# A change to a kernel

A Trainium2 kernel in Tile for eight cores. Each change is traced through the code before it is run; then its result is given, and at the end why.

## The inputs

From the reference program:

~~~python
kernel_name = 'mk_perceiver_d1_seqx_r4_1b18ce'
~~~

The reference program's inputs, by name, type and shape, before any split over the cores:

~~~text
x: bfloat16 [16, 64, 256]
ctx_1024: bfloat16 [16, 1601, 256]
L0_xattn_Wq: bfloat16 [256, 256]
L0_xattn_bq: bfloat16 [256]
L0_xattn_Wk: bfloat16 [256, 256]
L0_xattn_bk: bfloat16 [256]
L0_xattn_Wv: bfloat16 [256, 256]
L0_xattn_bv: bfloat16 [256]
L0_xattn_Wo: bfloat16 [256, 256]
L0_xattn_bo: bfloat16 [256]
L0_attn_W_in: bfloat16 [1160, 256]
L0_attn_W_conv: bfloat16 [512, 1, 4]
L0_attn_b_conv: bfloat16 [512]
L0_attn_A_log: bfloat16 [8, 64, 64]
L0_attn_D: bfloat16 [8, 64]
L0_attn_dt_bias: bfloat16 [8]
L0_attn_norm_w: bfloat16 [512]
L0_attn_W_out: bfloat16 [256, 512]
L0_ffn_Ws1: bfloat16 [256, 1024]
L0_ffn_bs1: bfloat16 [1024]
L0_ffn_Ws2: bfloat16 [512, 256]
L0_ffn_bs2: bfloat16 [256]
L0_ffn_We1: bfloat16 [12, 256, 1536]
L0_ffn_be1: bfloat16 [12, 1536]
L0_ffn_We2: bfloat16 [12, 768, 256]
L0_ffn_be2: bfloat16 [12, 256]
L0_ffn_Wr: bfloat16 [256, 12]
L0_ffn_br: bfloat16 [12]
~~~

## The kernel

This version passes the check below. Parts that the changes do not touch are left out, as marked.

~~~python
from contextlib import ExitStack
import numpy as np
import concourse.bass as bass
from concourse import mybir
F32 = mybir.dt.float32
F16 = mybir.dt.float16
BF16 = mybir.dt.bfloat16
I32 = mybir.dt.int32
AF = mybir.ActivationFunctionType
ALU = mybir.AluOpType
AX = mybir.AxisListType
ENG = mybir.EngineType
SCHED = {ENG.PE, ENG.Activation, ENG.DVE, ENG.Pool}
PSUM = bass.MemoryType.PSUM
DEBUG = None
S = 1601
SPAD = 1616
# ... lines 18 to 24 stand in the diff
def _consts():
    p = np.arange(128)
    c = np.zeros((128, 96), np.float32)
    for h in range(8):
        c[:, h] = 0.25 * (p // 16 == h)
    for b in range(2):
        c[:, 8 + b] = (p // 16) % 2 == b
    for d in range(16):
        c[:, 10 + d] = p % 16 == d
    t = 4 * (p % 16) + p // 32
# ... lines 35 to 44 stand in the diff
    out = outs[0]
    I = {k.replace("L0_", ""): v for k, v in ins.items()}
    cf_np, ch_np = _consts()
    cf_d = nc.inline_tensor(cf_np)
    ch_d = nc.inline_tensor(ch_np)
    with ExitStack() as top:
        const = top.enter_context(tc.tile_pool(name="const", bufs=1))
        small = top.enter_context(tc.tile_pool(name="small", bufs=2))
        wp = top.enter_context(tc.tile_pool(name="ffnw", bufs=1))
        mp = top.enter_context(tc.tile_pool(name="mamw", bufs=1))
        x_sb = const.tile([128, 256], BF16, name="x_sb")
# ... lines 56 to 62 stand in the diff
        nc.scalar.dma_start(out=rowsQ[2:4, :], in_=I["xattn_bk"].rearrange("(c p) -> c p", p=128))
        cf = const.tile([128, 96], F32, name="cf")
        nc.scalar.dma_start(out=cf[:], in_=cf_d[:, :])
# ... lines 66 to 71 stand in the diff
        tmask = cf[:, 26:90]
        mhalf = const.tile([128, 1], F32, name="mhalf")
        nc.gpsimd.memset(mhalf[:], -0.5)
        mhalf = mhalf[:]
        identb = const.tile([128, 128], BF16, name="identb")
        nc.vector.tensor_copy(out=identb[:], in_=ident)
        rz = const.tile([128, 1032], BF16, name="rz")
        nc.gpsimd.memset(rz[:], 0.0)
        be2 = const.tile([128, 256], BF16, name="be2")
        wtT = const.tile([128, 128], F16, name="wtT")
        ast = mp.tile([128, 8, 128], BF16, name="ast")
        xE = mp.tile([128, 2, 7, 2, 16], F16, name="xE")
        cz = mp.tile([128, 64, 32], F16, name="cz")
        rowsA = const.tile([128, 128], BF16, name="rowsA")
        rowsB = const.tile([28, 128], BF16, name="rowsB")
        be1v = I["ffn_be1"].rearrange("e (c p) -> (e c) p", p=128)
        def load_w(name, shape, src, eng, pool=const, dtype=BF16):
            t = pool.tile(shape, dtype, name=name)
            eng.dma_start(out=t[:], in_=src)
            return t
        def row(name):
            return I[name].rearrange("(a n) -> a n", a=1)
        ctx_pool_cm = tc.tile_pool(name="ctxp", bufs=1)
        ctx_pool = ctx_pool_cm.__enter__()
        ctxT = [ctx_pool.tile([128, 2, SPAD], BF16, name=f"ctxT{b}") for b in range(NB)]
        wk = load_w("wk", [128, 2, 256], I["xattn_Wk"].rearrange("(c p) n -> p c n", p=128), nc.scalar)
        wv = load_w("wv", [128, 2, 256], I["xattn_Wv"].rearrange("(c p) n -> p c n", p=128), nc.scalar)
        winT = mp.tile([128, 2, 1168], BF16, name="winT")
        woutT = mp.tile([128, 4, 256], BF16, name="woutT")
        def load_ctx(b):
            for s0, s1 in ((0, 512), (512, 1600)):
                nc.sync.dma_start_transpose(out=ctxT[b][:, :, s0:s1], in_=I["ctx_1024"][b, s0:s1, :])
# ... lines 104 to 116 stand in the diff
        for g in range(4):
            nc.sync.dma_start(
                out=rz[0:1, 512 + 128 * g : 640 + 128 * g].rearrange("a (h d) -> a h d", h=8),
                in_=row("attn_b_conv").rearrange("a (h g d) -> a g h d", h=8, g=4)[:, g],
# ... lines 121 to 124 left out
        wo = load_w("wo", [128, 2, 256], I["xattn_Wo"].rearrange("(c p) n -> p c n", p=128), nc.sync)
        Dbc = mp.tile([128, 512], BF16, name="Dbc")
        nc.sync.dma_start(out=Dbc[:], in_=I["attn_D"].rearrange("(a h) d -> a (h d)", a=1).to_broadcast([128, 512]))
        nc.sync.dma_start(out=rowsA[:], in_=be1v[0:128, :])
        nc.sync.dma_start(out=rowsB[24:28, :], in_=I["attn_norm_w"].rearrange("(c p) -> c p", p=128))
        nc.sync.dma_start(out=rowsB[16:24, :], in_=I["ffn_bs1"].rearrange("(c p) -> c p", p=128))
        nc.sync.dma_start(out=rowsB[0:16, :], in_=be1v[128:144, :])
        def layernorm(x_ap, name, dtype=F16):
# ... lines 133 to 138 left out
            nc.vector.tensor_scalar(out=ve[:], in0=mv[:, 1:2], scalar1=1e-5, scalar2=None, op0=ALU.add)
            nc.gpsimd.tensor_tensor(out=rs[:], in0=ve[:], in1=mhalf, op=ALU.pow)
            xn = const.tile([128, 256], dtype, name=name)
            nc.vector.tensor_scalar(out=xn[:], in0=x_ap, scalar1=mv[:, 0:1], scalar2=rs[:], op0=ALU.subtract, op1=ALU.mult)
            return xn
        vecs = const.tile([128, 160], F32, name="vecs")
# ... lines 145 to 149 left out
        man.__enter__()
        with ExitStack() as st:
            pre = st.enter_context(tc.tile_pool(name="preps", bufs=1, space=PSUM))
            vps = pre.tile([128, 4], BF16, name="vps")
            nc.tensor.transpose(vps[:], rowsQ[:], identb[:4, :4])
            nc.scalar.copy(out=vecs[:, 156:160], in_=vps[:])
            qn = layernorm(x_sb[:], "qn")
            tp = pre.tile([128, 2, 128], F16, name="tp")
            for c in range(2):
                nc.tensor.transpose(tp[:, c, :], qn[:, c * 128 : (c + 1) * 128], ident)
            qnT = const.tile([128, 2, 128], F16, name="qnT")
            nc.vector.tensor_copy(out=qnT[:], in_=tp[:])
            qbd = [const.tile([128, 2, 512], F16, name=f"qbd{b}") for b in range(NB)]
            qpss = []
            for c in range(2):
                qps = pre.tile([128, 128], F32, name=f"qps{c}")
                qpss.append(qps)
                for ci in range(2):
                    nc.tensor.matmul(qps[:], wq[:, ci, c * 128 : (c + 1) * 128], qnT[:, ci, :], start=ci == 0, stop=ci == 1)
            qsb = const.tile([128, 2, 128], F16, name="qsb")
            for c in range(2):
                nc.vector.tensor_copy(out=qsb[:, c, :], in_=qpss[c][:, :])
            def prep_q(b):
                for c in range(2):
                    nc.vector.scalar_tensor_tensor(
                        out=qbd[b][:, c, :].rearrange("p (h l) -> p h l", h=8),
                        in0=qsb[:, c, b * 64 : (b + 1) * 64].unsqueeze(1).to_broadcast([128, 8, 64]),
                        scalar=bq[:, c : c + 1],
                        in1=bm.unsqueeze(2).to_broadcast([128, 8, 64]),
                        op0=ALU.add,
# ... lines 180 to 185 stand in the diff
        at_e = mp.tile([128, 8, 128], F16, name="at_e")
        pm = mp.tile([128, 128], F32, name="pm")
        identf = const.tile([128, 128], F32, name="identf")
        wrf = const.tile([128, 2, E], F32, name="wrf")
# ... lines 190 to 198 stand in the diff
            nc.vector.tensor_scalar(out=wof[:, c, :], in0=woutT[:, c, :], scalar1=nw[:, c : c + 1], scalar2=None, op0=ALU.mult)
        def prep_misc():
            nc.gpsimd.tensor_scalar(
                out=Dp[:].rearrange("p (g h d) -> p h g d", g=4, h=8), in0=Dbc[:].rearrange("p (h g d) -> p h g d", h=8, g=4), scalar1=0.5, scalar2=1.0, op0=ALU.mult, op1=ALU.mult
# ... lines 203 to 206 left out
        def prep_a():
# ... lines 208 to 212 left out
        nc.gpsimd.memset(cz[:], 0.0)
        nc.gpsimd.tensor_copy(out=identf[:], in_=ident)
        for g in range(4):
            for b in range(2):
                nc.sync.dma_start(
                    out=ast[32 * g + 16 * b : 32 * g + 16 * b + 16, :, 64 * b : 64 * b + 64],
                    in_=I["attn_A_log"][:, 16 * g : 16 * g + 16, :].rearrange("h d n -> d h n"),
                )
        nc.sync.dma_start(out=be2[0:E, :], in_=I["ffn_be2"][:, :])
        nc.sync.dma_start(out=be2[E : E + 1, :], in_=row("ffn_bs2"))
        wr = load_w("wr", [128, 2, E], I["ffn_Wr"].rearrange("(c p) n -> p c n", p=128), nc.sync)
        brb = load_w("brb", [128, E], row("ffn_br").to_broadcast([128, E]), nc.sync)
        ws1 = load_w("ws1", [128, 2, 1024], I["ffn_Ws1"].rearrange("(c p) n -> p c n", p=128), nc.sync, wp)
        ws2 = load_w("ws2", [128, 4, 256], I["ffn_Ws2"].rearrange("(c p) n -> p c n", p=128), nc.sync, wp)
        we1, we2 = [], []
        def load_expert(e, pool):
            we1.append(load_w(f"we1_{e}", [128, 2, 1536], I["ffn_We1"][e].rearrange("(c p) n -> p c n", p=128), nc.sync, pool))
            we2.append(load_w(f"we2_{e}", [128, 6, 256], I["ffn_We2"][e].rearrange("(c p) n -> p c n", p=128), nc.sync, pool))
# ... lines 231 to 237 stand in the diff
        steps = []
        for b in range(NB):
            for g in range(4):
                n = min(512, S - 512 * g)
                for t0 in range(0, n, 256):
                    m = min(256, n - t0)
                    steps.append((b, g, t0, (m + 127) // 128, min(128, m), n))
        def attention(sbig, safe):
            with ExitStack() as st:
                sfx = "s" if safe else "f"
                sp = st.enter_context(tc.tile_pool(name="sps" + sfx, bufs=2, space=PSUM))
                kp = st.enter_context(tc.tile_pool(name="kps" + sfx, bufs=1, space=PSUM))
# ... lines 250 to 264 stand in the diff
                        nc.vector.tensor_scalar(out=kt[:, c, :n], in0=kps[:, :n], scalar1=bk[:, c : c + 1], scalar2=None, op0=ALU.add)
                def emit_s(k, i):
                    b, g, t0, nt, r, n = steps[k]
                    if i == 0:
                        ees[k] = work.tile([128, 2, 1024], BF16, name="ee", bufs=5)
                    kt, s0 = kts[b, g], t0 + i * 128
                    sps = sp.tile([128, 1024], F32, name="sps")
                    for c in range(2):
                        nc.tensor.matmul(sps[:r, c * 512 : (c + 1) * 512], kt[:, c, s0 : s0 + r], qbd[b][:, c, :], start=True, stop=True)
                    if safe:
                        mx = work.tile([128, 16], BF16, name="mx")
                        nc.vector.tensor_reduce(out=mx[:r], in_=sps[:r, :].rearrange("p (h l) -> p h l", l=64), axis=AX.X, op=ALU.max, negate=True)
                        for c in range(2):
                            nc.tensor.matmul(
                                sps[:r, c * 512 : (c + 1) * 512],
                                identb[:r, :r],
                                mx[:r, c * 8 : c * 8 + 8].unsqueeze(2).to_broadcast([r, 8, 64]),
# ... lines 282 to 285 left out
                    nc.scalar.activation(out=ees[k][:r, i, :], in_=sps[:r, :], func=AF.Exp)
                def emit_add(k, i):
                    b, g, t0, nt, r, n = steps[k]
                    if i == 0:
                        e1s[k] = work.tile([128, 2, 16, 32], BF16, name="e1", bufs=3)
                    e4 = ees[k][:r, i, :].rearrange("p (h l) -> p h l", l=64)
                    nc.gpsimd.tensor_tensor(out=e1s[k][:r, i], in0=e4[:, :, 0:32], in1=e4[:, :, 32:64], op=ALU.add)
                def emit_v(k):
                    b, g, t0, nt, r, n = steps[k]
                    vps = vp.tile([128, 2, 256], F32, name="vps")
                    for i in range(nt):
                        s0 = g * 512 + t0 + i * 128
                        nc.tensor.matmul(vps[:r, i, :], ones[:, :r], bv, start=True, stop=False)
                        for ci in range(2):
                            nc.tensor.matmul(vps[:r, i, :], ctxT[b][:, ci, s0 : s0 + r], wv[:, ci, :], start=False, stop=ci == 1)
                    return vps
                def emit_e2(k):
                    b, g, t0, nt, r, n = steps[k]
                    e2s[k] = work.tile([128, 2, 16, 16], BF16, name="e2")
                    nc.vector.tensor_tensor(out=e2s[k][:r, :nt], in0=e1s[k][:r, :nt, :, 0:16], in1=e1s[k][:r, :nt, :, 16:32], op=ALU.add)
                def sums(k):
                    b, g, t0, nt, r, n = steps[k]
                    idx = b * 13 + g * 4 + t0 // 128
                    return sbig[:r, idx : idx + nt, :]
                def emit_sum(k):
                    b, g, t0, nt, r, n = steps[k]
                    nc.vector.tensor_reduce(out=sums(k), in_=e2s[k][:r, :nt], axis=AX.X, op=ALU.add)
                def emit_rec(k):
                    b, g, t0, nt, r, n = steps[k]
                    recs[k] = work.tile([128, 2, 16], F32, name="rec")
                    nc.vector.reciprocal(out=recs[k][:r, :nt], in_=sums(k))
                def emit_vv(k, vps):
                    b, g, t0, nt, r, n = steps[k]
                    vvs[k] = work.tile([128, 2, 256], BF16, name="vv")
                    nc.vector.tensor_tensor(
                        out=vvs[k][:r, :nt].rearrange("p t (h d) -> p t h d", d=16),
                        in0=vps[:r, :nt].rearrange("p t (h d) -> p t h d", d=16),
                        in1=recs[k][:r, :nt].unsqueeze(3).to_broadcast([r, nt, 16, 16]),
                        op=ALU.mult,
                    )
                def emit_attn(k):
                    b, g, t0, nt, r, n = steps[k]
                    if b not in accs:
                        accs[b] = ap.tile([128, 2, 128], F32, name="acc")
                    acc = accs[b]
                    first, last = g == 0 and t0 == 0, g == 3
                    for i in range(nt):
                        for c in range(2):
                            for j in range(4):
                                h0 = c * 8 + 2 * j
                                nc.tensor.matmul(
                                    acc[32 * j : 32 * j + 32, c, :],
                                    vvs[k][:r, i, h0 * 16 : h0 * 16 + 32],
                                    ees[k][:r, i, h0 * 64 : h0 * 64 + 128],
                                    start=first and i == 0 and c == 0,
                                    stop=last and i == nt - 1,
                                    tile_position=(0, 32 * j),
                                    skip_group_check=True,
                                )
                    if last:
                        tmp = work.tile([128, 2, 64], F32, name="dtmp")
                        nc.vector.tensor_scalar(out=tmp[:], in0=acc[:, :, 0:64], scalar1=par[0], scalar2=None, op0=ALU.mult)
                        nc.vector.scalar_tensor_tensor(out=attT[:, :, b * 64 : (b + 1) * 64], in0=acc[:, :, 64:128], scalar=par[1], in1=tmp[:], op0=ALU.mult, op1=ALU.add)
# ... lines 349 to 367 stand in the diff
                            emit_s(k, 1)
# ... lines 369 to 376 stand in the diff
                        for f, a in preps.pop(k, ()):
                            f(*a)
                    if 1 <= k <= ns:
                        emit_rec(k - 1)
        sbig = const.tile([128, 26, 16], F32, name="sbig")
        nc.gpsimd.memset(sbig[:], 1.0)
# ... lines 383 to 398 stand in the diff
            nc.vector.tensor_copy(out=vecs[:, 0:128], in_=vps2[:])
            vps3 = fp.tile([128, 28], BF16, name="vps3")
            nc.tensor.transpose(vps3[:], rowsB[:], identb[:28, :28])
            nc.vector.tensor_copy(out=vecs[:, 128:156], in_=vps3[:])
            for c in range(4):
                prep_out(c)
            wps = fp.tile([128, 2, 8], BF16, name="wps")
            for ci in range(2):
# ... lines 407 to 413 stand in the diff
        with tc.tile_pool(name="x1ps", bufs=1, space=PSUM) as pp:
            ps = pp.tile([128, 256], F32, name="x1p")
            nc.tensor.matmul(ps[:], ones, bo, start=True, stop=False)
            for c in range(2):
                nc.tensor.matmul(ps[:], attT[:, c, :], wo[:, c, :], start=False, stop=c == 1)
            nc.vector.tensor_tensor(out=x1[:], in0=ps[:], in1=x_sb[:], op=ALU.add)
        def dump(t):
            o = const.tile([128, 256], BF16, name="dump")
# ... lines 422 to 425 left out
        x2 = const.tile([128, 256], F32, name="x2")
        man = tc.manual_schedule(engines=SCHED)
        man.__enter__()
        with ExitStack() as st:
# ... lines 430 to 437 stand in the diff
            nc.tensor.matmul(xps[:], ones, bcp, start=True, stop=False)
            xn = layernorm(x1[:], "xn1")
            tp = [pp.tile([128, 128], F16, name=f"tp1{c}") for c in range(2)]
            for c in range(2):
                nc.tensor.transpose(tp[c][:], xn[:, c * 128 : (c + 1) * 128], ident)
            for c, cp in ((0, nc.vector.tensor_copy), (1, nc.scalar.copy)):
                src = tp[c][:].rearrange("p (b j q) -> p q b j", b=2, q=4)
                cp(out=xE[:, c, 3:7], in_=src)
                cp(out=xE[:, c, 0:3, :, 1:16], in_=src[:, 1:4, :, 0:15])
            def perm(ci, k):
# ... lines 448 to 456 stand in the diff
                    for ci in range(2):
                        nc.tensor.matmul(
                            bcps[64 * b : 64 * b + 64, i, :],
                            winT[:, ci, 1024 + 64 * i : 1088 + 64 * i],
                            xE[:, ci, 3:7, b, :],
                            start=i == 0 and ci == 0,
# ... lines 463 to 519 stand in the diff
                def emit_x(j):
                    xbs[j] = sw.tile([128, 4, 512], F16, name="xb", bufs=3)
                    for b in range(2):
                        nc.sync.dma_start(
                            out=xbs[j][64 * b : 64 * b + 64],
                            in_=xd[:].rearrange("(a q k) c -> a k q c", a=1, q=4)[:, 16 * b + j].to_broadcast([64, 4, 512]),
                        )
                def emit_b(j):
                    bbs[j] = sw.tile([128, 4, 512], F16, name="bb")
# ... lines 529 to 535 stand in the diff
                            nc.tensor.matmul(
                                ars[g][:, h * 64 : (h + 1) * 64],
                                at_e[32 * g : 32 * g + 32, h, :],
                                m[32 * g : 32 * g + 32, :, t0 : t0 + 4, h].rearrange("p d t -> p t d"),
                                start=True,
                                stop=True,
                                tile_position=(32 * g, 0),
                            )
# ... lines 544 to 568 stand in the diff
                        if t == 0:
                            hss[t] = bbs[0][:, 0, :]
                        else:
                            m = hp.tile([128, 2, 256], F16, name="m")
                            hn = hp.tile([128, 2, 256], F16, name="hn", bufs=9)
                            for u in range(2):
                                nc.vector.tensor_tensor(
                                    out=m[:, u, :].rearrange("p (a d) -> p a d", d=16),
                                    in0=aas[j][:, 16 * u : 16 * u + 16, q, :],
                                    in1=prev[:, 256 * u : 256 * u + 256].rearrange("p (a d) -> p a d", d=16),
                                    op=ALU.mult,
                                )
                            for u in range(2):
# ... lines 582 to 588 stand in the diff
                cs = slice(256 * u, 256 * u + 256)
                nc.vector.tensor_tensor(out=y2[:, cs], in0=yps[:, cs], in1=yd[:, cs], op=ALU.add)
            for u in range(2):
                nc.vector.tensor_tensor(
                    out=yg[:].rearrange("p (h g d) -> p g h d", h=8, g=4)[:, 2 * u : 2 * u + 2],
                    in0=y2[:].rearrange("p (g h d) -> p g h d", g=4, h=8)[:, 2 * u : 2 * u + 2],
                    in1=zs[:].rearrange("p (g h d) -> p g h d", g=4, h=8)[:, 2 * u : 2 * u + 2],
                    op=ALU.mult,
                )
            yps_cm.__exit__(None, None, None)
            sq = tw.tile([128, 512], F32, name="sq", tag="t")
            ssq = mw.tile([128, 1], F32, name="ssq")
            nc.scalar.activation(out=sq[:], in_=yg[:], func=AF.Square, accum_out=ssq[:])
            rv = mw.tile([128, 2], F32, name="rv")
            nc.vector.tensor_scalar(out=rv[:, 0:1], in0=ssq[:], scalar1=1.0 / 512, scalar2=4e-6, op0=ALU.mult, op1=ALU.add)
            nc.gpsimd.tensor_tensor(out=rv[:, 1:2], in0=rv[:, 0:1], in1=mhalf, op=ALU.pow)
            with tc.tile_pool(name="ops", bufs=1, space=PSUM, reuse_waits="tile") as pp2:
                tp2 = pp2.tile([128, 4, 128], F16, name="tp2")
                ygT = mw.tile([128, 4, 128], F16, name="ygT")
                for c in range(4):
                    nc.tensor.transpose(tp2[:, c, :], yg[:, c * 128 : (c + 1) * 128], ident)
                for b, cp in ((0, nc.vector.tensor_copy), (1, nc.scalar.copy)):
# ... lines 611 to 619 left out
                rn = mw.tile([128, 1], F32, name="rn")
                nc.vector.tensor_copy(out=rn[:], in_=rps[:])
                nc.vector.scalar_tensor_tensor(out=x2[:], in0=ops[:], scalar=rn[:], in1=x1[:], op0=ALU.mult, op1=ALU.add)
# ... lines 623 to 625 left out
        with ExitStack() as st:
            fw = st.enter_context(tc.tile_pool(name="fwork", bufs=1, reuse_waits="tile"))
            gw = st.enter_context(tc.tile_pool(name="gwork", bufs=3, reuse_waits="tile"))
# ... lines 629 to 632 left out
            x2h = fw.tile([128, 2, 128], F16, name="x2h")
            with tc.tile_pool(name="rps", bufs=1, space=PSUM, reuse_waits="tile") as rp:
# ... lines 635 to 643 left out
                nc.vector.tensor_tensor(out=lg[:], in0=lp[:], in1=brb[:], op=ALU.add)
# ... lines 645 to 648 left out
                nc.scalar.activation(out=dl[:, 1:2], in_=dl[:, 0:1], func=AF.Exp, scale=1.0 / 1.5)
                nc.vector.tensor_scalar(out=dl[:, 2:3], in0=dl[:, 1:2], scalar1=1.0, scalar2=None, op0=ALU.add)
                nc.vector.reciprocal(out=dl[:, 3:4], in_=dl[:, 2:3])
                w2 = fw.tile([128, 1], F32, name="w2")
                nc.vector.tensor_tensor(out=w2[:], in0=dl[:, 1:2], in1=dl[:, 3:4], op=ALU.mult)
                k1 = fw.tile([128, E], F32, name="k1")
                nc.vector.tensor_scalar(out=k1[:], in0=lg[:], scalar1=m8[:, 0:1], scalar2=dl[:, 3:4], op0=ALU.is_equal, op1=ALU.mult)
                k2 = fw.tile([128, E], F32, name="k2")
                nc.vector.tensor_scalar(out=k2[:], in0=lg[:], scalar1=m8[:, 1:2], scalar2=w2[:], op0=ALU.is_equal, op1=ALU.mult)
# ... lines 658 to 661 left out
            pas = st.enter_context(tc.tile_pool(name="pas", bufs=3, space=PSUM, reuse_waits="tile"))
            pgs = st.enter_context(tc.tile_pool(name="pgs", bufs=3, space=PSUM, reuse_waits="tile"))
            yps2 = st.enter_context(tc.tile_pool(name="yps2", bufs=2, space=PSUM, reuse_waits="tile"))
            accs = [x2]
# ... lines 666 to 686 left out
                py = yps2.tile([128, 256], F32, name="py")
# ... lines 688 to 713 left out
        with tc.collective(replica_groups=[list(range(8))], shared_outs=[every[:]], sems=1) as cc:
            (recv,) = cc.sems
            cc.remote_dma_broadcast_einops(every[:], mine[:], remote_sem=recv, repeat="R p f -> S p R f")
            cc.wait_inc(recv, 16, acquire=[every[:]])
        nc.sync.dma_start(out=out.rearrange("(r b) l d -> (b l) r d", r=8), in_=every[:])
~~~

## The check

Each version is built for the chip and then run in the instruction-level simulator with its race detector on. The run must end, and the outputs must be finite and agree with the reference within bounds. A version can fail by a data race, a semaphore race, a deadlock, NaN or inf, wrong values, a read of memory that it has not written, or a refusal by the build. The simulator fills memory that was never written with NaN and refuses most reads of bytes that still belong to an earlier tile. Tile gives a tile its slot at its first write; tiles of one tag take their slots in the order in which the code first writes them, while other ready work may be reordered; a deadlock over slots is found when the kernel is built.

## Change 1, to the kernel above

~~~diff
--- before.py
+++ after.py
@@ -18,7 +18,6 @@
 NB = 2
 E = 12
 NEARLY = 9
-TQ = 16
 def input_shard_spec():
     ax = ("core_a", "core_b", "hbm")
     return {"x": (ax, None, None), "ctx_1024": (ax, None, None)}
@@ -35,10 +34,13 @@
     for k in range(64):
         c[:, 26 + k] = t == k
     c[:, 90] = -0.5
-    h = np.zeros((128, 384), np.float16)
+    h = np.zeros((128, 656), np.float16)
     h[:, :128] = np.eye(128)
     h[:, 128:256] = ((p[:, None] // 16) % 2) == ((p[None, :] // 16) % 2)
     h[:, 256:384] = 1.0
+    h[:, 640:656] = (p[:, None] % 16) == np.arange(16)[None]
+    for j in range(2):
+        h[:, 384 + 128 * j : 512 + 128 * j] = (p[:, None] % 32) == 16 * (p[None, :] // 64) + j
     return c, h
 def kernel(tc, ins, outs):
     nc = tc.nc
@@ -56,7 +58,7 @@
         nc.sync.dma_start(out=x_sb[:], in_=I["x"].rearrange("b l d -> (b l) d"))
         wq = const.tile([128, 2, 256], BF16, name="wq")
         nc.scalar.dma_start(out=wq[:], in_=I["xattn_Wq"].rearrange("(c p) n -> p c n", p=128))
-        chh = const.tile([128, 384], F16, name="chh")
+        chh = const.tile([128, 656], F16, name="chh")
         nc.scalar.dma_start(out=chh[:], in_=ch_d[:, :])
         rowsQ = const.tile([4, 128], BF16, name="rowsQ")
         nc.scalar.dma_start(out=rowsQ[0:2, :], in_=I["xattn_bq"].rearrange("(c p) -> c p", p=128))
@@ -66,6 +68,8 @@
         ident = chh[:, 0:128]
         ind = chh[:, 128:256]
         ones = chh[:, 256:384]
+        dmh = chh[:, 640:656]
+        sel = [chh[:, 384 + 128 * j : 512 + 128 * j] for j in range(2)]
         bm = cf[:, 0:8]
         par = [cf[:, 8:9], cf[:, 9:10]]
         dm = cf[:, 10:26]
@@ -104,13 +108,14 @@
             for c in range(2):
                 nc.sync.dma_start(out=ctxT[b][:, c, 1600:1601], in_=I["ctx_1024"][b, 1600:1601, c * 128 : (c + 1) * 128].rearrange("a p -> p a"))
         load_ctx(0)
+        wcr = ctx_pool.tile([128, 512, 4], BF16, name="wcr")
+        nc.sync.dma_start(out=wcr[:], in_=I["attn_W_conv"].rearrange("d (a o) k -> a o d k", a=1)[:, 0].to_broadcast([128, 512, 4]))
+        wcb = ctx_pool.tile([128, 4, 512], BF16, name="wcb")
         nc.sync.dma_start(out=rz[0:1, 0:256], in_=row("xattn_bv"))
         bv = rz[:, 0:256]
         load_ctx(1)
         nc.sync.dma_start_transpose(out=winT[:, :, 0:1152], in_=I["attn_W_in"][0:1152, :])
         nc.sync.dma_start_transpose(out=woutT[:], in_=I["attn_W_out"][:, :])
-        wcb = mp.tile([128, 512, 4], BF16, name="wcb")
-        nc.sync.dma_start(out=wcb[:], in_=I["attn_W_conv"].rearrange("d (a o) k -> a o d k", a=1)[:, 0].to_broadcast([128, 512, 4]))
         wdt = load_w("wdt", [8, 256], I["attn_W_in"][1152:1160, :], nc.sync)
         nc.sync.dma_start(out=rz[0:1, 256:512], in_=row("xattn_bo"))
         bo = rz[:, 256:512]
@@ -180,6 +185,7 @@
                         op1=ALU.mult,
                     )
             prep_q(0)
+            prep_q(1)
         wcv = mp.tile([128, 2, 4, 512], F16, name="wcv")
         wof = mp.tile([128, 4, 256], F16, name="wof")
         Dp = mp.tile([128, 512], F16, name="Dp")
@@ -190,9 +196,9 @@
         wts = const.tile([128, 16], F32, name="wts")
         def prep_conv(ci, k):
             nc.vector.tensor_tensor(
-                out=wcv[:, ci, k, :].rearrange("p (g h d) -> p h g d", g=4, h=8),
-                in0=winT[:, ci, 512:1024].rearrange("p (h g d) -> p h g d", h=8, g=4),
-                in1=wcb[:, :, k].rearrange("p (h g d) -> p h g d", h=8, g=4),
+                out=wcv[:, ci, k, :].rearrange("p (g h d) -> p g h d", g=4, h=8),
+                in0=winT[:, ci, 512:1024].rearrange("p (h g d) -> p g h d", h=8, g=4),
+                in1=wcb[:, k].rearrange("p (g h d) -> p g h d", g=4, h=8),
                 op=ALU.mult,
             )
         def prep_out(c):
@@ -231,7 +237,13 @@
         for e in range(NEARLY):
             load_expert(e, wp)
         nc.gpsimd.tensor_copy(out=pm[:], in_=ident.rearrange("p (q b j) -> p b j q", q=4, b=2))
-        preps = {2: [(prep_q, (1,))], 6: [(prep_a, ())], 7: [(prep_misc, ())]}
+        flag = const.tile([128, 8], F32, name="flag")
+        def prep_flag():
+            nc.vector.tensor_reduce(out=flag[:, 0:1], in_=sbig[:, 0:23].rearrange("p a b -> p (a b)"), axis=AX.X, op=ALU.max)
+            nc.vector.tensor_reduce(out=flag[:, 2:3], in_=sbig[:, 0:23].rearrange("p a b -> p (a b)"), axis=AX.X, op=ALU.min)
+        for k in range(4):
+            nc.gpsimd.tensor_copy(out=wcb[:, k].rearrange("p (g h d) -> p h g d", g=4, h=8), in_=wcr[:, :, k].rearrange("p (h g d) -> p h g d", h=8, g=4))
+        preps = {13: [(prep_flag, ())], 6: [(prep_a, ())], 7: [(prep_misc, ())]}
         for i in range(8):
             preps.setdefault(5 + i, []).append((prep_conv, (i % 2, i // 2)))
         attT = const.tile([128, 2, 128], F16, name="attT")
@@ -250,15 +262,18 @@
                 vp = st.enter_context(tc.tile_pool(name="vps" + sfx, bufs=2, space=PSUM))
                 ap = st.enter_context(tc.tile_pool(name="aps" + sfx, bufs=1, space=PSUM))
                 work = st.enter_context(tc.tile_pool(name="awork" + sfx, bufs=2))
-                kts, ees, e1s, e2s, recs, vvs, accs = {}, {}, {}, {}, {}, {}, {}
-                def emit_k(b, g, c):
+                kts, kpss, ees, e1s, e2s, recs, vvs, accs = {}, {}, {}, {}, {}, {}, {}, {}
+                def emit_kmm(b, g, c):
                     n = min(512, S - 512 * g)
                     if c == 0:
-                        kts[b, g] = work.tile([128, 2, 512], F16, name="kt")
-                    kt = kts[b, g]
+                        kts[b, g] = work.tile([128, 2, 512], F16, name="kt", bufs=3)
                     kps = kp.tile([128, 512], F32, name="kps")
+                    kpss[b, g, c] = kps
                     for ci in range(2):
                         nc.tensor.matmul(kps[:, :n], wk[:, ci, c * 128 : (c + 1) * 128], ctxT[b][:, ci, g * 512 : g * 512 + n], start=ci == 0, stop=ci == 1)
+                def emit_kev(b, g, c):
+                    n = min(512, S - 512 * g)
+                    kt, kps = kts[b, g], kpss.pop((b, g, c))
                     if c == 0 or (b, g) == (0, 0):
                         nc.scalar.activation(out=kt[:, c, :n], in_=kps[:, :n], func=AF.Identity, bias=bk[:, c : c + 1])
                     else:
@@ -349,19 +364,29 @@
                 ns = len(steps)
                 if safe:
                     st.enter_context(tc.manual_schedule(engines=SCHED))
-                emit_k(0, 0, 0)
-                emit_k(0, 0, 1)
+                for c in range(2):
+                    emit_kmm(0, 0, c)
+                    emit_kev(0, 0, c)
+                kplan = {}
+                for b in range(NB):
+                    for i, h in enumerate(((1, 0), (1, 1), (2, 0), (2, 1), (3, 0), (3, 1))):
+                        kplan.setdefault(7 * b + min(i, 4), []).append((b,) + h)
+                kplan[5] = [(1, 0, 0)]
+                kplan[6] = [(1, 0, 1)]
                 for k in range(ns + 3):
-                    nxt = steps[k + 1] if k + 1 < ns else None
-                    newk = nxt is not None and nxt[2] == 0
                     if k < ns:
                         emit_s(k, 0)
+                    todo = kplan.get(k, ())
+                    for bgc in todo[:1]:
+                        emit_kmm(*bgc)
+                        emit_kev(*bgc)
                     if 2 <= k <= ns + 1:
                         emit_vv(k - 2, emit_v(k - 2))
+                    for bgc in todo[1:]:
+                        emit_kmm(*bgc)
+                        emit_kev(*bgc)
                     if 1 <= k <= ns:
                         emit_e2(k - 1)
-                    if newk:
-                        emit_k(nxt[0], nxt[1], 0)
                     if k < ns:
                         emit_add(k, 0)
                         if steps[k][3] > 1:
@@ -369,8 +394,6 @@
                             emit_add(k, 1)
                     if 1 <= k <= ns:
                         emit_sum(k - 1)
-                    if newk:
-                        emit_k(nxt[0], nxt[1], 1)
                     if 3 <= k:
                         emit_attn(k - 3)
                     if not safe:
@@ -383,16 +406,16 @@
         attention(sbig, False)
         man.__exit__(None, None, None)
         assert not preps
-        flag = const.tile([128, 4], F32, name="flag")
-        nc.vector.tensor_reduce(out=flag[:, 0:1], in_=sbig[:].rearrange("p a b -> p (a b)"), axis=AX.X, op=ALU.max)
-        nc.vector.tensor_reduce(out=flag[:, 1:2], in_=sbig[:].rearrange("p a b -> p (a b)"), axis=AX.X, op=ALU.min)
-        nc.vector.tensor_scalar(out=flag[:, 2:3], in0=flag[:, 0:1], scalar1=1e30, scalar2=None, op0=ALU.is_gt)
-        bad = const.tile([128, 1], F16, name="bad")
-        nc.vector.scalar_tensor_tensor(out=bad[:], in0=flag[:, 1:2], scalar=1e-30, in1=flag[:, 2:3], op0=ALU.is_lt, op1=ALU.add)
+        nc.vector.tensor_reduce(out=flag[:, 1:2], in_=sbig[:, 23:26].rearrange("p a b -> p (a b)"), axis=AX.X, op=ALU.max)
+        nc.vector.tensor_reduce(out=flag[:, 3:4], in_=sbig[:, 23:26].rearrange("p a b -> p (a b)"), axis=AX.X, op=ALU.min)
+        nc.vector.tensor_scalar(out=flag[:, 4:6], in0=flag[:, 0:2], scalar1=1e30, scalar2=None, op0=ALU.is_gt)
+        bad = const.tile([128, 2], F16, name="bad")
+        nc.vector.scalar_tensor_tensor(out=bad[:], in0=flag[:, 2:4], scalar=1e-30, in1=flag[:, 4:6], op0=ALU.is_lt, op1=ALU.add)
         badi = const.tile([1, 1], I32, name="badi")
         with tc.tile_pool(name="flps", bufs=1, space=PSUM) as fp:
             fps = fp.tile([1, 1], F32, name="fps")
-            nc.tensor.matmul(fps[:], bad[:], ones[:, 0:1], start=True, stop=True)
+            for i in range(2):
+                nc.tensor.matmul(fps[:], bad[:, i : i + 1], ones[:, 0:1], start=i == 0, stop=i == 1)
             nc.vector.tensor_copy(out=badi[:], in_=fps[:])
             vps2 = fp.tile([128, 128], BF16, name="vps2")
             nc.tensor.transpose(vps2[:], rowsA[:], identb[:])
@@ -407,7 +430,7 @@
                 nc.tensor.transpose(wps[:, ci, :], wdt[:, ci * 128 : (ci + 1) * 128], identb[:8, :8])
             nc.vector.tensor_copy(out=winT[:, :, 1152:1160], in_=wps[:])
         nbad = nc.values_load(badi[0:1, 0:1], min_val=0, max_val=256)
-        with tc.If(nbad > 0):
+        with tc.If(nbad > 0, preferred_fallthrough_block=False):
             attention(sbig, True)
         ctx_pool_cm.__exit__(None, None, None)
         x1 = const.tile([128, 256], F32, name="x1")
@@ -430,8 +453,13 @@
             dram = st.enter_context(tc.tile_pool(name="dram", bufs=1, space=bass.MemoryType.DRAM))
             mw = st.enter_context(tc.tile_pool(name="mwork", bufs=1, reuse_waits="tile"))
             tw = st.enter_context(tc.tile_pool(name="twork", bufs=2, reuse_waits="tile"))
+            yps_cm = tc.tile_pool(name="yps", bufs=1, space=PSUM, reuse_waits="tile")
+            yp = yps_cm.__enter__()
+            yps = yp.tile([128, 512], F32, name="yps")
+            zps = yp.tile([128, 512], F32, name="zps")
             sps = ExitStack()
             pp = sps.enter_context(tc.tile_pool(name="mps", bufs=1, space=PSUM, reuse_waits="tile"))
+            dbp = pp.tile([128, 512], F32, name="dbp")
             dps = pp.tile([128, 8], F32, name="dps")
             nc.tensor.matmul(dps[:], ones, dtb_row, start=True, stop=False)
             xps = pp.tile([128, 512], F32, name="xps")
@@ -448,9 +476,6 @@
                 return xE[:, ci, k : k + 4].rearrange("p q b j -> p (q b j)")
             for ci in range(2):
                 nc.tensor.matmul(dps[:], perm(ci, 3), winT[:, ci, 1152:1160], start=False, stop=ci == 1)
-            for ci in range(2):
-                for k in range(4):
-                    nc.tensor.matmul(xps[:], perm(ci, k), wcv[:, ci, k, :], start=False, stop=ci == 1 and k == 3)
             bcps = pp.tile([128, 2, 64], F32, name="bcps")
             for i in range(2):
                 for b in range(2):
@@ -463,57 +488,61 @@
                             stop=ci == 1,
                             skip_group_check=True,
                         )
-            zps = pp.tile([128, 512], F32, name="zps")
             for ci in range(2):
-                nc.tensor.matmul(zps[:], perm(ci, 3), winT[:, ci, 0:512].rearrange("p (h g d) -> p g h d", h=8, g=4), start=ci == 0, stop=ci == 1)
+                for k in range(4):
+                    nc.tensor.matmul(xps[:], perm(ci, k), wcv[:, ci, k, :], start=False, stop=ci == 1 and k == 3)
             mxv = mw.tile([128, 8], F32, name="mxv")
             av = mw.tile([128, 8], F32, name="av")
             nc.vector.tensor_scalar(out=mxv[:], in0=dps[:], scalar1=0.0, scalar2=None, op0=ALU.max)
             nc.vector.scalar_tensor_tensor(out=av[:], in0=mxv[:], scalar=-2.0, in1=dps[:], op0=ALU.mult, op1=ALU.add)
-            th = tw.tile([128, 512], F32, name="th", tag="t")
-            nc.scalar.activation(out=th[:], in_=xps[:], func=AF.Tanh, scale=0.5)
             eu = mw.tile([128, 8], F32, name="eu")
             nc.scalar.activation(out=eu[:], in_=av[:], func=AF.Exp)
             lu = mw.tile([128, 8], F32, name="lu")
             nc.scalar.activation(out=lu[:], in_=eu[:], func=AF.Ln, bias=1.0)
+            bt = mw.tile([128, 64], F32, name="bt")
+            nc.vector.tensor_scalar(out=bt[:], in0=bcps[:, 0, :], scalar1=0.5, scalar2=None, op0=ALU.mult)
+            for b in range(2):
+                base = cz[64 * b : 64 * b + 64, 0, :]
+                dst = bass.AP(base.tensor, base.offset + b * 16, [base.ap[0], [32, 4], [129, 16]])
+                nc.vector.tensor_copy(out=dst, in_=bcps[64 * b : 64 * b + 64, 1, :].rearrange("p (q j) -> p q j", q=4))
+            dtk = mw.tile([128, 8], F32, name="dtk")
+            nc.vector.tensor_tensor(out=dtk[:], in0=mxv[:], in1=lu[:], op=ALU.add)
+            dx = mw.tile([128, 64, 8], F16, name="dx")
+            nc.vector.tensor_tensor(out=dx[:], in0=dtk[:].unsqueeze(1).to_broadcast([128, 64, 8]), in1=tmask.unsqueeze(2).to_broadcast([128, 64, 8]), op=ALU.mult)
+            nc.tensor.matmul(dbp[:], ind, dx[:].rearrange("p t h -> p (t h)"), start=True, stop=True)
+            for ci in range(2):
+                nc.tensor.matmul(zps[:], perm(ci, 3), winT[:, ci, 0:512].rearrange("p (h g d) -> p g h d", h=8, g=4), start=ci == 0, stop=ci == 1)
+            th = tw.tile([128, 512], F32, name="th", tag="t")
+            nc.scalar.activation(out=th[:], in_=xps[:], func=AF.Tanh, scale=0.5)
             xin = mw.tile([128, 512], F16, name="xin")
             nc.vector.scalar_tensor_tensor(out=xin[:], in0=th[:], scalar=1.0, in1=xps[:], op0=ALU.add, op1=ALU.mult)
             xd = dram.tile([128, 512], F16, name="xd")
             nc.sync.dma_start(out=xd[:], in_=xin[:])
-            bt = mw.tile([128, 64], F32, name="bt")
-            nc.vector.tensor_scalar(out=bt[:], in0=bcps[:, 0, :], scalar1=0.5, scalar2=None, op0=ALU.mult)
-            dtk = mw.tile([128, 8], F32, name="dtk")
-            nc.vector.tensor_tensor(out=dtk[:], in0=mxv[:], in1=lu[:], op=ALU.add)
-            dx = mw.tile([128, 64, 8], F16, name="dx")
-            nc.vector.tensor_tensor(out=dx[:], in0=dtk[:].unsqueeze(1).to_broadcast([128, 64, 8]), in1=tmask.unsqueeze(2).to_broadcast([128, 64, 8]), op=ALU.mult)
-            dbp = pp.tile([128, 512], F32, name="dbp")
-            nc.tensor.matmul(dbp[:], ind, dx[:].rearrange("p t h -> p (t h)"), start=True, stop=True)
             dtb = mw.tile([128, 64, 8], F16, name="dtb")
-            nc.vector.tensor_copy(out=dtb[:, :TQ], in_=dbp[:].rearrange("p (t h) -> p t h", h=8)[:, :TQ])
-            nc.scalar.copy(out=dtb[:, TQ:], in_=dbp[:].rearrange("p (t h) -> p t h", h=8)[:, TQ:])
-            mm0 = mw.tile([128, 16, TQ, 8], F16, name="mm0")
-            mm1 = mw.tile([128, 16, 64 - TQ, 8], F16, name="mm1")
-            for d in range(16):
-                if d % 3 == 2:
-                    nc.gpsimd.tensor_scalar(out=mm0[:, d], in0=dtb[:, :TQ], scalar1=dm[:, d : d + 1], scalar2=1.0, op0=ALU.mult, op1=ALU.mult)
-                else:
-                    nc.vector.tensor_scalar(out=mm0[:, d], in0=dtb[:, :TQ], scalar1=dm[:, d : d + 1], scalar2=None, op0=ALU.mult)
-            for b in range(2):
-                base = cz[64 * b : 64 * b + 64, 0, :]
-                dst = bass.AP(base.tensor, base.offset + b * 16, [base.ap[0], [32, 4], [129, 16]])
-                nc.vector.tensor_copy(out=dst, in_=bcps[64 * b : 64 * b + 64, 1, :].rearrange("p (q j) -> p q j", q=4))
+            nc.vector.tensor_copy(out=dtb[:, :16], in_=dbp[:].rearrange("p (t h) -> p t h", h=8)[:, :16])
+            nc.scalar.copy(out=dtb[:, 16:], in_=dbp[:].rearrange("p (t h) -> p t h", h=8)[:, 16:])
+            spans = ((0, 4), (4, 8), (8, 16), (16, 32), (32, 48), (48, 64))
+            mms = [mw.tile([128, 16, t1 - t0, 8], F16, name=f"mm{i}") for i, (t0, t1) in enumerate(spans)]
+            for i, eng in ((0, nc.vector), (1, nc.gpsimd), (2, nc.gpsimd)):
+                t0, t1 = spans[i]
+                n = (t1 - t0) * 8
+                eng.tensor_tensor(
+                    out=mms[i][:].rearrange("p d t h -> p d (t h)"),
+                    in0=dtb[:, t0:t1].rearrange("p t h -> p (t h)").unsqueeze(1).to_broadcast([128, 16, n]),
+                    in1=dmh.unsqueeze(2).to_broadcast([128, 16, n]),
+                    op=ALU.mult,
+                )
+            zs = mw.tile([128, 512], F16, name="zs")
             thz = tw.tile([128, 512], F32, name="thz", tag="t")
-            nc.scalar.activation(out=thz[:], in_=zps[:], func=AF.Tanh, scale=0.5)
-            zs = mw.tile([128, 512], F16, name="zs")
-            nc.vector.scalar_tensor_tensor(out=zs[:], in0=thz[:], scalar=1.0, in1=zps[:], op0=ALU.add, op1=ALU.mult)
             yd = tw.tile([128, 512], F32, name="yd", tag="t")
-            nc.gpsimd.tensor_tensor(out=yd[:], in0=xin[:], in1=Dp[:], op=ALU.mult)
+            def late_front():
+                nc.scalar.activation(out=thz[:], in_=zps[:], func=AF.Tanh, scale=0.5)
+                nc.gpsimd.tensor_tensor(out=yd[:], in0=xin[:], in1=Dp[:], op=ALU.mult)
+            def late_z():
+                nc.vector.scalar_tensor_tensor(out=zs[:], in0=thz[:], scalar=1.0, in1=zps[:], op0=ALU.add, op1=ALU.mult)
             sps.close()
-            yps_cm = tc.tile_pool(name="yps", bufs=1, space=PSUM, reuse_waits="tile")
-            yp = yps_cm.__enter__()
-            yps = yp.tile([128, 512], F32, name="yps")
             with ExitStack() as sc:
-                argp = sc.enter_context(tc.tile_pool(name="argp", bufs=7, space=PSUM, reuse_waits="tile"))
+                argp = sc.enter_context(tc.tile_pool(name="argp", bufs=6, space=PSUM, reuse_waits="tile"))
                 sw = sc.enter_context(tc.tile_pool(name="swork", bufs=2, reuse_waits="tile"))
                 hp = sc.enter_context(tc.tile_pool(name="hpool", bufs=2, reuse_waits="tile"))
                 aas, bbs, xbs, hss = {}, {}, {}, {}
@@ -529,7 +558,8 @@
                     for q in range(4):
                         nc.gpsimd.tensor_scalar(out=bbs[j][:, q, :], in0=xbs[j][:, q, :], scalar1=bt[:, 16 * q + j : 16 * q + j + 1], scalar2=1.0, op0=ALU.mult, op1=ALU.mult)
                 def emit_a(j):
-                    m, t0 = (mm0, 4 * j) if 4 * j < TQ else (mm1, 4 * j - TQ)
+                    i = j if j < 2 else 2 if j < 4 else j // 4 + 2
+                    m, t0 = mms[i], 4 * j - spans[i][0]
                     ars = [argp.tile([128, 512], F32, name="ar") for g in range(4)]
                     for h in range(8):
                         for g in range(4):
@@ -544,25 +574,38 @@
                     aas[j] = sw.tile([128, 32, 4, 16], F16, name="a")
                     for g in range(4):
                         nc.scalar.activation(out=aas[j][:, 8 * g : 8 * g + 8].rearrange("p h t d -> p (h t d)"), in_=ars[g][:], func=AF.Exp, scale=-1.0)
-                def emit_mm1(d0, d1):
+                def emit_mm(i, d0, d1):
+                    t0, t1 = spans[i]
                     for d in range(d0, d1):
-                        nc.scalar.activation(out=mm1[:, d], in_=dtb[:, TQ:], func=AF.Copy, scale=dm[:, d : d + 1])
+                        nc.scalar.activation(out=mms[i][:, d], in_=dtb[:, t0:t1], func=AF.Copy, scale=dm[:, d : d + 1])
+                def emit_b_pe(j):
+                    bbs[j] = sw.tile([128, 4, 512], F16, name="bb")
+                    pbs = [argp.tile([128, 512], F32, name="ar") for q in range(4)]
+                    for q in range(4):
+                        nc.tensor.matmul(pbs[q][:], sel[j][32 * q : 32 * q + 32, :], xin[32 * q : 32 * q + 32, :], start=True, stop=True, tile_position=(32 * q, 0))
+                    for q in range(4):
+                        sc_ = bt[:, 16 * q + j : 16 * q + j + 1]
+                        if q < 2:
+                            nc.vector.tensor_scalar(out=bbs[j][:, q, :], in0=pbs[q][:], scalar1=sc_, scalar2=None, op0=ALU.mult)
+                        else:
+                            nc.scalar.activation(out=bbs[j][:, q, :], in_=pbs[q][:], func=AF.Copy, scale=sc_)
                 def emit_y(j):
                     for q in range(4):
                         nc.tensor.matmul(yps[32 * q : 32 * q + 32, :], cz[:, 4 * j + q, :], hss.pop(4 * j + q), start=j == 0, stop=j == 15, tile_position=(0, 32 * q))
-                for j in range(3):
+                for j in range(1, 4):
                     emit_x(j)
                 emit_a(0)
-                emit_mm1(0, 4)
-                emit_b(0)
+                emit_b_pe(0)
                 prev = None
                 for j in range(16):
                     if j < 15:
                         emit_a(j + 1)
-                        if j < 2:
-                            emit_mm1(4 + 6 * j, 10 + 6 * j)
+                        if j < 11 and j % 4 < 3:
+                            d0 = 5 * (j % 4)
+                            emit_mm(j // 4 + 3, d0, 16 if j % 4 == 2 else d0 + 5)
+                    if j < 15:
                         emit_b(j + 1)
-                    if j < 13:
+                    if 1 <= j < 13:
                         emit_x(j + 3)
                     for q in range(4):
                         t = 4 * j + q
@@ -582,7 +625,13 @@
                                 nc.vector.tensor_tensor(out=hn[:, u, :], in0=m[:, u, :], in1=bbs[j][:, q, 256 * u : 256 * u + 256], op=ALU.add)
                             hss[t] = hn[:].rearrange("p u c -> p (u c)")
                         prev = hss[t]
-                    emit_y(j)
+                    if j == 1:
+                        late_front()
+                    if j == 3:
+                        late_z()
+                    if j > 0:
+                        emit_y(j - 1)
+                emit_y(15)
             y2 = tw.tile([128, 512], F32, name="y2", tag="t")
             yg = mw.tile([128, 512], F16, name="yg")
             for u in range(2):
~~~

### Trace

1. Hunks in order.
   - `TQ` goes.
   - `chh` grows from 384 to 656 columns, adding `sel[0..1]` and `dmh`.
   - `wcb` leaves `mp`. `wcr` (DMA) and a permuted `wcb` are now in `ctx_pool`.
   - `prep_q(1)` moves early.
   - `prep_conv` is re-permuted.
   - `prep_flag` is added at step 13, and four Pool copies fill `wcb`.
   - `emit_k` splits into `emit_kmm`/`emit_kev`. `kt` gets 3 buffers, with `kplan` timing.
   - `flag`/`bad` become two columns, and `fps` accumulates twice.
   - `tc.If` gains a keyword.
   - `yps` and `zps` open before `mps`. Front-end work is reordered.
   - `mm0/mm1` become six `mms`.
   - `argp` drops from 7 to 6. `emit_b_pe(0)` replaces `emit_x(0)`/`emit_b(0)`.
   - `thz`, `yd`, `zs` move into the scan, and `emit_y` lags by one.

2. Constants. Columns 0–383 are as before, `sel` takes 384–511 and 512–639, and `dmh` takes 640–655; the total is 656. `p[:, None] % 16 == np.arange(16)` gives [128,16]. All are loaded by the one `chh` DMA, so nothing is read unwritten.

3. `wcb`. The Pool copy writes `wcb[:, k]` seen as (g h d) from `wcr[:, :, k]` seen as (h g d), both in h,g,d order. `prep_conv` reads `wcb[:, k]` as g,h,d, takes `winT` as "p (h g d) -> p g h d", and writes `wcv` in (g h d) order. The product per channel is the old one. The first `prep_conv` runs at k=5; the copies are traced earlier, so the dependency is recorded. The Pool queue waits there only for the `wcr` DMA, which needs nothing from Pool. `ctx_pool` closes after the last reader.

4. SBUF space. In attention the growth is about 4096 (`wcr` plus moved `wcb` less the old one), 544 (`chh`) and 2048 (`kt`), near 6.7 KB. Rough total:
   - const 22.5 KB;
   - `wp` 4096+2048+9·9216 = 89088;
   - `mp` 28608;
   - ctx 12928+8192 = 21120;
   - work about 38000.

   This is near 199300 bytes, against about 208 KiB usable by the Trainium skill's SBUF page. Left-out tiles would have to exceed about 13 KB. In the scan phase `mms` sum to 16·64·8·2 = 16384, the same as `mm0+mm1`, and `mp` loses 4096.

5. K schedule. Each b has 7 steps: g0 at k=0,1, g1 at 2,3, g2 at 4,5, g3 at 6. `kplan`: 0:(0,1,0), 1:(0,1,1), 2:(0,2,0), 3:(0,2,1), 4: both of (0,3), 5–6: (1,0), then 7..11 likewise for b=1. Each is complete before its first `emit_s`: (0,1) after k=1 and used at 2; (0,3) after 4 and used at 6; (1,0) after 6 and used at 7; (1,3) after 11 and used at 13. Slots: (0,3) takes that of (0,0), last read at k=1; (1,0) at k=5 takes that of (0,1), last read at k=3; (1,1) at k=7 takes that of (0,2), last read at k=5. Single `kps`: each `emit_kmm` is followed by its `emit_kev` before the next one. ACT and DVE reach those evacuations behind work that depends only on earlier PE instructions. No cycle.

6. Flag. Does `sbig[:, 0:23]` miss anything at k=13? `emit_sum(12)` has then run; step 11 writes 13+8 = 21,22, step 12 writes 23,24, and step 13 writes 25. The later reduction covers 23:26, so the split is exact. Columns 0,1 hold maxima and 2,3 minima; `flag[:, 4:6]` is written before it is read. `fps` uses `start=i == 0, stop=i == 1` into one element: a proper group. The bound 256 could be exceeded only if the sums are extreme in nearly all rows. `assert not preps` holds: keys 5–13 are all popped, because k runs to 16. `preferred_fallthrough_block` is a builder keyword; nothing printed refutes it.

7. PSUM in the mamba part. `yps`, `zps`: 2 banks. `mps`: `dbp`, `dps`, `xps`, `tp10`, `tp11`, `bcps`: 6. Total 8. In the scan: 2 + `argp` 6 = 8. `sps.close()` precedes `argp`, and `yp` outlives both, so closing is nested. `zps` stays allocated until `yps_cm.__exit__`, so the late `thz`/`zs` reads are valid.

8. Front order. PE: dps, bcps, xps, dbp, zps. `dbp` waits for `dx` on DVE, which waits for `lu` on ACT, which waits for `dps`. ACT puts `th` after `lu`, and `xin` follows on DVE. No wait points backwards. `cz` is memset on Pool long before its DVE fill.

9. `mms`. For `emit_a(j)`: j=0 uses 0, 1 uses 1, 2–3 use 2, 4–7 use 3, 8–11 use 4, 12–15 use 5; offsets are 0,0,0/4, then 0,4,8,12. `emit_mm` at j=0,1,2 fills 3 over d 0–5, 5–10, 10–16; 4,5,6 fill 4; 8,9,10 fill 5. First uses are `emit_a(4)` at j=3, `emit_a(8)` at j=7, `emit_a(12)` at j=11. All are complete. The three initial ones use SBUF operands only, which is legal for Pool: `dtb` broadcast over d times `dmh`, the same value as `dm`.

10. `emit_b_pe(0)`. `xin` rows are 32q+16b+j by `perm`. `sel[0][32q+r, m]` is one where r = 16·(m//64), so output halves b=0,1 receive rows 32q and 32q+16, exactly what `emit_x(0)` would broadcast. Each q has its own bank, so the row-tile collision the Trainium skill warns of in PSUM does not arise. Slots: `emit_a(0)` holds four, `pbs` take the two free ones and two released by ACT's exps; `emit_a(1)` then needs the remaining exps and reads of `pbs`, all earlier on ACT and DVE. GpSimd touches none of them.

11. `xb`: `emit_x(1..3)`, then 4..15 from j=1..12. Tile 4 takes the slot of `xbs[1]`, read by `emit_b(1)` at j=0. Good.

12. The lagged `emit_y`. `hss[0]` is `bbs[0][:, 0, :]`, and `bb` has two buffers. `emit_b(2)`, traced at j=1, takes the slot of `bbs[0]`, yet `emit_y(0)`, the last reader, is traced later, at the end of j=1. Is this a cycle? Pool blocks at `emit_b(2)` until PE runs `emit_y(0)`. PE before that needs `emit_a(2)`: `mms[2]` (written on Pool before `emit_b(1)`), and `argp` slots freed by exps and reads of `pbs`. `emit_y(0)` needs `hss[0..3]`, from `bbs[0]` and `aas[0]`. The j=1 DVE chain uses `bbs[1]`. None needs `bbs[2]` or a later Pool instruction. The wait resolves if slots are granted as engines progress; the tile still has its data until released, so no stale read follows. From j=2 the `bb` readers are only chain steps of the preceding iteration.

13. `hn`, 9 buffers. At the end of j=1: t=1..7 live, 7. At j=2, `emit_y(0)` has been traced: t=4..11, 8. Steady 8, the last likewise. `emit_y(15)` follows the loop, inside the pool. Starts and stops stay at j=0 and 15.

14. Tag "t", 2 buffers, in write order `th`, `thz`, `yd`, `y2`, `sq`. `yd` takes the slot of `th`, read by `xin`; `y2` takes that of `thz`, read by `late_z` at j=3; `sq` follows `yd`. `yd` on Pool sits behind `emit_b(2)`, which step 12 closes. `zs` and `yd` are written before `y2`/`yg`.

15. Weighing. No fault was found. The riskiest access is the slot wait of `emit_b(2)` on a later-traced `emit_y(0)`. It closes because `emit_y(j - 1)` at j=1 depends on `bbs[0]`, `aas[0]`, `cz` and `emit_a(2)`, none of which needs `bbs[2]` or a later Pool instruction. A slot deadlock at build is the remaining worry, then the unseen keyword of `tc.If`. The forecast is a pass.

Verdict before the run: it passes the check (chance of passing: 79 in 100).

### Result

The version passed the check.

## Why change 1 passed

A near version was refused by the build:

~~~text
ValueError: Not enough space for pool "hpool" with 11 kb per partition, max_allocated=0 in MemoryType.SB. There was 10.59375 kb per partition left
Pool allocated at kernel.py:531
~~~

From that version to this one (the hunks that bear on the fault; 11 others are left out):

~~~diff
--- before.py
+++ after.py
@@ -109,4 +109,7 @@
                 nc.sync.dma_start(out=ctxT[b][:, c, 1600:1601], in_=I["ctx_1024"][b, 1600:1601, c * 128 : (c + 1) * 128].rearrange("a p -> p a"))
         load_ctx(0)
+        wcr = ctx_pool.tile([128, 512, 4], BF16, name="wcr")
+        nc.sync.dma_start(out=wcr[:], in_=I["attn_W_conv"].rearrange("d (a o) k -> a o d k", a=1)[:, 0].to_broadcast([128, 512, 4]))
+        wcb = ctx_pool.tile([128, 4, 512], BF16, name="wcb")
         nc.sync.dma_start(out=rz[0:1, 0:256], in_=row("xattn_bv"))
         bv = rz[:, 0:256]
@@ -114,6 +117,4 @@
         nc.sync.dma_start_transpose(out=winT[:, :, 0:1152], in_=I["attn_W_in"][0:1152, :])
         nc.sync.dma_start_transpose(out=woutT[:], in_=I["attn_W_out"][:, :])
-        wcb = mp.tile([128, 512, 4], BF16, name="wcb")
-        nc.sync.dma_start(out=wcb[:], in_=I["attn_W_conv"].rearrange("d (a o) k -> a o d k", a=1)[:, 0].to_broadcast([128, 512, 4]))
         wdt = load_w("wdt", [8, 256], I["attn_W_in"][1152:1160, :], nc.sync)
         nc.sync.dma_start(out=rz[0:1, 256:512], in_=row("xattn_bo"))
@@ -195,7 +197,7 @@
         def prep_conv(ci, k):
             nc.vector.tensor_tensor(
-                out=wcv[:, ci, k, :].rearrange("p (g h d) -> p h g d", g=4, h=8),
-                in0=winT[:, ci, 512:1024].rearrange("p (h g d) -> p h g d", h=8, g=4),
-                in1=wcb[:, :, k].rearrange("p (h g d) -> p h g d", h=8, g=4),
+                out=wcv[:, ci, k, :].rearrange("p (g h d) -> p g h d", g=4, h=8),
+                in0=winT[:, ci, 512:1024].rearrange("p (h g d) -> p g h d", h=8, g=4),
+                in1=wcb[:, k].rearrange("p (g h d) -> p g h d", g=4, h=8),
                 op=ALU.mult,
             )
@@ -240,5 +242,7 @@
             nc.vector.tensor_reduce(out=flag[:, 0:1], in_=sbig[:, 0:23].rearrange("p a b -> p (a b)"), axis=AX.X, op=ALU.max)
             nc.vector.tensor_reduce(out=flag[:, 2:3], in_=sbig[:, 0:23].rearrange("p a b -> p (a b)"), axis=AX.X, op=ALU.min)
-        preps = {13: [(prep_flag, ())], 2: [(prep_q, (1,))], 6: [(prep_a, ())], 7: [(prep_misc, ())]}
+        for k in range(4):
+            nc.gpsimd.tensor_copy(out=wcb[:, k].rearrange("p (g h d) -> p h g d", g=4, h=8), in_=wcr[:, :, k].rearrange("p (h g d) -> p h g d", h=8, g=4))
+        preps = {13: [(prep_flag, ())], 6: [(prep_a, ())], 7: [(prep_misc, ())]}
         for i in range(8):
             preps.setdefault(5 + i, []).append((prep_conv, (i % 2, i // 2)))
~~~

The tightest place is SBUF in the scan phase. `hpool` needs two `m` buffers of 1024 bytes and nine `hn` of 1024: 11264 bytes, the 11 kb of the message. The near version had 10.59375 kb left, 10848 bytes, so it missed by 416. The deciding rule is in the message: a pool must fit what is left when it opens.

There `wcb = mp.tile([128, 512, 4], BF16, name="wcb")` kept 4096 bytes per partition in `mp`, which is still open at the scan. Here `wcr` and `wcb` both come from `ctx_pool`, and `ctx_pool_cm.__exit__(None, None, None)` runs before `mwork`, `swork` and `hpool` open. The listed hunks change no other tile alive at the scan, so about 14.59 kb should be left (inferred, not printed).

The older passing kernel also kept `wcb` in `mp`. Its `chh` was 544 bytes smaller, while `flag` and `bad` grow only inside the 32 bytes to which a tile is padded, so roughly 11392 bytes were free, about 128 more than needed (inferred; that margin was not printed).

The move also keeps the last reader before the close: `prep_conv` reads `wcb[:, k]` at steps 5 to 12 of the fast attention.

On a chip. No chip run of this version is shown, and a pass in the simulator leaves that open.

The trace in hindsight. The forecast was right. Step 4 came closest: "`mp` loses 4096" is the saving that makes `hpool` fit. But it totalled only the attention phase and never weighed the scan's growth in `chh` against that saving, though that is where space was short; step 15 ranked a slot wait first. Step 6 is false where it says the bound 256 is exceeded only if sums are "extreme in nearly all rows": a row with both extremes in both columns counts 4, so 65 of 128 rows give 260. Step 5 is too narrow in "depends only on earlier PE instructions": DVE also waits for Pool, whose `emit_add` writes the `e1` that `emit_e2` reads; that wait too points backwards, so its conclusion stands. The pass settles the build's acceptance of the `emit_b(2)` slot wait and of `preferred_fallthrough_block`, which step 6 took on a guess. Step 4's total rested partly on left-out tiles.

To carry over. When constants grow in a kernel with phased pools, compare the net bytes alive in each phase, here the scan where `hpool` opens. A buffer moved to a pool that closes earlier leaves its bytes to the pools that open after that close; here its last reader also precedes that close.
